# A change to a kernel

A Trainium2 kernel in raw Bass. Each change is traced through the code before it is run; then its result is given, and at the end why.

## The inputs

From the reference program:

~~~python
kernel_name = 'mk_hybrid_d2_jaxref_r8_569aa2'
~~~

The reference program's inputs, by name, type and shape:

~~~text
L0_attn_a_x: float32 [8, 512, 128]
L0_attn_a_ln_w: float32 [2, 128]
L0_attn_a_ln_b: float32 [2, 128]
L0_attn_a_W_in: float32 [2, 128, 512]
L0_attn_a_b_in: float32 [2, 512]
L0_attn_a_conv_w: float32 [2, 256, 4]
L0_attn_a_conv_b: float32 [2, 256]
L0_attn_a_W_xproj: float32 [2, 256, 96]
L0_attn_a_W_dt: float32 [2, 64, 256]
L0_attn_a_b_dt: float32 [2, 256]
L0_attn_a_A_log: float32 [2, 256, 16]
L0_attn_a_D: float32 [2, 256]
L0_attn_a_W_out: float32 [2, 256, 128]
L0_attn_a_b_out: float32 [2, 128]
L0_attn_a_Wg: float32 [256, 128]
L0_attn_a_bg: float32 [128]
L0_attn_a_Wv: float32 [256, 128]
L0_attn_a_bv: float32 [128]
L0_attn_b_Wq: float32 [128, 128]
L0_attn_b_bq: float32 [128]
L0_attn_b_Wk: float32 [128, 128]
L0_attn_b_bk: float32 [128]
L0_attn_b_Wv: float32 [128, 128]
L0_attn_b_bv: float32 [128]
L0_attn_b_Wo: float32 [128, 128]
L0_attn_b_bo: float32 [128]
L0_ffn_gate_w: float32 [128, 8]
L0_ffn_w1: float32 [8, 128, 256]
L0_ffn_b1: float32 [8, 256]
L0_ffn_ln1_g: float32 [8, 256]
L0_ffn_ln1_b: float32 [8, 256]
L0_ffn_w2: float32 [8, 256, 128]
L0_ffn_b2: float32 [8, 128]
L0_ffn_ln_g: float32 [128]
L0_ffn_ln_b: float32 [128]
L1_attn_a_Wq: float32 [128, 128]
L1_attn_a_Wk: float32 [128, 128]
L1_attn_a_Wv: float32 [128, 128]
L1_attn_a_Wg: float32 [128, 128]
L1_attn_a_Wo: float32 [128, 128]
L1_attn_a_gn_w: float32 [128]
L1_attn_a_gn_b: float32 [128]
L1_attn_b_wq: float32 [128, 32]
L1_attn_b_bq: float32 [32]
L1_attn_b_wqc: float32 [32, 0]
L1_attn_b_bqc: float32 [0]
L1_attn_b_wqr: float32 [128, 128]
L1_attn_b_bqr: float32 [128]
L1_attn_b_wkv: float32 [128, 32]
L1_attn_b_bkv: float32 [32]
L1_attn_b_wkr: float32 [128, 128]
L1_attn_b_bkr: float32 [128]
L1_attn_b_wkc: float32 [32, 0]
L1_attn_b_bkc: float32 [0]
L1_attn_b_wv: float32 [32, 128]
L1_attn_b_bv: float32 [128]
L1_attn_b_wo: float32 [128, 128]
L1_attn_b_bo: float32 [128]
L1_ffn_Wq: float32 [128, 128]
L1_ffn_Wk: float32 [128, 128]
L1_ffn_Wv: float32 [128, 128]
L1_ffn_Wo: float32 [128, 128]
L1_ffn_bo: float32 [128]
L1_ffn_Wr: float32 [128, 8]
L1_ffn_We1: float32 [8, 128, 512]
L1_ffn_be1: float32 [8, 512]
L1_ffn_We2: float32 [8, 512, 128]
L1_ffn_be2: float32 [8, 128]
L1_ffn_ln1_g: float32 [128]
L1_ffn_ln1_b: float32 [128]
L1_ffn_ln2_g: float32 [128]
L1_ffn_ln2_b: float32 [128]
~~~

## The kernel

This version passes the check below. Parts that the changes do not touch are left out, as marked.

~~~python
import concourse.bass as bass
from concourse import mybir
from contextlib import ExitStack
import numpy as np
FP32 = mybir.dt.float32
BF16 = mybir.dt.bfloat16
ALU = mybir.AluOpType
ACT = mybir.ActivationFunctionType
AXX = mybir.AxisListType.X
P = 128
T = 512
NT = T // P
SLOTS = 2
H = 16
# ... lines 15 to 18 left out
NS = 16
RK = 64
# ... lines 21 to 36 left out
WEIGHTS = [
    ("ln_w", 2), ("ln_b", 2), ("b_in", 8), ("conv_w", 4 * TAPS), ("conv_b", 4), ("b_dt", 4),
    ("A", 4 * NS), ("D", 4), ("b_out", 2), ("bg", 1), ("bv", 1), ("bq_lin", 1),
    ("b1", 2 * E), ("g1", 2 * E), ("be_ln1", 2 * E), ("be1", 4 * E),
    ("bqr", 1), ("bqr_rot", 1), ("bkr", 1), ("bkr_rot", 1), ("bkv", 1),
    ("W_in", 2 * 2 * DI), ("W_x", 2 * 2 * (RK + 2 * NS)), ("W_dt", 2 * DI), ("W_out", 2 * 2 * P),
# ... lines 43 to 52 left out
W_AT, W_WIDTH = layout(WEIGHTS)
ROWS = [
    ("lin_bk", P), ("lin_bv", P), ("lin_bo", P), ("ln_g", P), ("ln_be", P), ("gn_w", P), ("gn_b", P),
    ("f_bo", P), ("f_ln1g", P), ("f_ln1b", P), ("f_ln2g", P), ("f_ln2b", P), ("lat_bv", P), ("lat_bo", P),
]
R_AT, R_WIDTH = layout(ROWS)
CONSTS = [
    ("ident", P), ("anti", P), ("sel32", 2 * NS), ("sel8", E), ("mask_q", P), ("mask_k", P),
    ("blocks", P), ("block16", H), ("earlier", E * E), ("gamma_chunk", 1),
    ("k_decay", P), ("q_decay", P), ("decay", H * P),
# ... lines 63 to 68 stand in the diff
    "load": {"x_loaded": 16},
    "norm": NORM,
# ... lines 71 to 79 stand in the diff
                "bank0": 2, "bank1": NT, "bank2": NT, "bank3": 1},
    "moe0_first": {"hidden": 2, "bank0": 1, "bank1": 1, "bank2": 1},
    "moe0": {"hidden": 2, "bank0": 1, "bank1": 1, "bank2": 1, "bank3": 1},
    "moe0_out": {"var": 1, "rstd": 1, "added": 1, "bank0": 1, "bank3": 1},
    "linear": {"negative": 1, "elu": 1, "features": 1, "kv": 1, "context": 1, "bank0": 2, "bank1": 2,
               "bank2": 1, "bank3": 1},
    "project": {"bank2": 1, "bank3": 1},
    "ret_in": {"table": 32, "rotated": 2, "k_decayed": 1, "q_parts": 1, "k_parts": 1, "gate": 1, "q_decayed": 1,
               "entering": 1, "bank0": 2, "bank1": 2, "bank2": 2, "bank3": 2},
    "stack": {"ones": 1, "parts_out": 64, "stacked": 16 * 4 * len(RUNS)},
    "ret_head_first": {"bank0": 1},
    "ret_head": {"retained": 1, "bank0": 1},
    "ret_out": {"var": 1, "rstd": 1, "context": 1, "bank2": 1},
    "attn_in": {"q_parts": 1, "k_parts": 1, "bank0": 1, "bank1": 1, "bank2": 1},
    "lat_in": {"table": 32, "rotated": 2, "activated": 2, "q_parts": 1, "k_parts": 1, "bank0": 2, "bank1": 2,
               "bank2": 1, "bank3": 1},
    "row_max": {"bank0": 1, "bank1": 1, "bank2": 1, "bank3": 1},
    "max_rows": {"max_parts": 1, "max_out": 16, "max_stacked": 32, "bank0": 1},
    "attend_first": {"multiplied": 3, "bank1": 4},
    "attend": {"multiplied": 4, "bank1": 4},
    "attend_turn2": {"multiplied": 4, "gathered": 1, "bank1": 4, "bank2": 1},
    "attend_turn3": {"multiplied": 4, "gathered": 1, "bank1": 4, "bank3": 1},
    "attended": {"multiplied": 1, "gathered": 1, "context": 1, "bank3": 1},
    "moe1_in": {"var": 1, "rstd": 1, "normed": 1, "exped": 1, "above": 1, "exped_again": 1, "weighed": 1,
                "bank0": 1, "bank1": 1, "bank3": 1},
    "moe1_first": {"bank0": 2, "bank1": 2},
    "moe1": {"bank0": 2, "bank1": 2, "bank2": 1},
    "moe1_out": {"var": 1, "rstd": 1, "added": 1, "bank2": 1, "bank3": 1},
# ... lines 108 to 114 stand in the diff
    "moe1_in": (6, 8, 1), "moe1_first": 4, "moe1": (3.5, 3.5), "moe1_out": (5, 8), "store": 2, "rest": 5,
}
# ... lines 117 to 123 stand in the diff
    experts0 += [("moe0" if e else "moe0_first", e) for e in range(E)] + [("moe0_out", 0)]
    linear = [("norm", 0), ("linear", 0), ("project", ("lin_Wo", "lin_bo", 1.0, "X"))]
    retention = [("norm", 0), ("ret_in", 0), ("stack", 0)]
    retention += [("ret_head" if h else "ret_head_first", h) for h in range(H)]
    retention += [("ret_out", 0), ("project", ("ret_Wo", None, 0.5, "X"))]
    def attention(causal):
        part = [("stack", 0)] + [("row_max", (h, causal)) for h in range(H)] + [("max_rows", 0)]
        kinds = {0: "attend_first", 2: "attend_turn2", 4: "attend_turn3", 6: "attend_turn2"}
        part += [(kinds.get(a2, "attend"), (a2, causal)) for a2 in range(HP)]
        return part + [("attended", causal)]
    experts1 = [("norm", 0), ("attn_in", 0)] + attention(False) + [("project", ("f_Wo", "f_bo", 1.0, "W"))]
    experts1 += [("moe1_in", 0)] + [("moe1" if e else "moe1_first", e) for e in range(E)] + [("moe1_out", 0)]
    latent = [("norm", 0), ("lat_in", 0)] + attention(True) + [("project", ("lat_wo", "lat_bo", 1.0, "X"))]
# ... lines 137 to 156 left out
class Program:
    def __init__(self, nc, steps):
# ... lines 159 to 161 left out
        rest = [kind for kind, _ in steps].index("rest")
# ... lines 163 to 165 left out
        self.before = {}
# ... lines 167 to 173 left out
        self.names = sorted({name for kind, _ in steps for name in RAISES[kind]})
    def check(self):
        for part, slot, pos in self.before:
            kind, arg = self.steps[pos]
            for name, n in RAISES[kind].items():
                for key in (name, name + "_drained") if name[:4] == "bank" else (name,):
                    got = self.raised.get((part, slot, pos, key), 0)
                    assert got == n, (part, kind, arg, key, got, n)
class Cursor:
# ... lines 183 to 185 left out
    def sem(self, name):
        return self.prog.sems[name, self.slot]
    def nth(self, name, k=1):
        return self.base.get(name, 0) + k
    def past(self, name, back=0):
        assert self.base.get(name, 0) >= back
        return self.base.get(name, 0) - back
    def raises(self, name, by=1):
        self.count(name, by)
        return self.sem(name)
# ... lines 196 to 198 left out
    def filled(self, b):
        return self.prog.sems[f"filled{b}", self.slot]
    def drained(self, b):
        return self.prog.sems[f"drained{b}", self.slot]
    def fills(self, b):
        self.count(f"bank{b}")
        return self.filled(b)
    def drains(self, b):
        self.count(f"bank{b}_drained")
        return self.drained(b)
    def fill(self, b, j=0):
        return self.base.get(f"bank{b}", 0) + j + 1
    def fill_before(self, b, j=0):
        return self.fill(b, j) - 1
    def fill_past(self, b, back=0):
        assert self.base.get(f"bank{b}", 0) >= back
        return self.base.get(f"bank{b}", 0) - back
    def link(self, ins):
        self.own["n"] += 1
        ins.then_inc(self.own["sem"], 1)
        self.eng.wait_ge(self.own["sem"], self.own["n"])
def network(nc, x, wts, rows, consts, tables, out):
    steps = schedule()
    prog = Program(nc, steps)
    stack = ExitStack()
    with stack:
        def sb(name, shape, dt=FP32):
            return stack.enter_context(nc.sbuf_tensor(name, shape, dt))
        def dram(name, shape, dt):
            return nc.dram_tensor(name, shape, dt, kind="Internal").ap()
# ... lines 229 to 231 left out
        def w(name, lo=0, n=None):
            at, width = W_AT[name]
            return Wt[:, at + lo:at + (lo + n if n is not None else width)]
# ... lines 235 to 240 left out
        identb = sb("identb", [P, P], BF16)
        maskb = sb("maskb", [P, 2, P], BF16)
        half_ident = sb("half_ident", [P, 2, P], BF16)
        half_mask = sb("half_mask", [P, 2, P], BF16)
        selb = sb("selb", [3 * 2 * NS, 2 * NS], BF16)
        sel8b = sb("sel8b", [3 * E, E], BF16)
        G = sb("G", [P, E, P])
        ce = sb("ce", [P, E])
        half_bin = sb("half_bin", [P, 8])
# ... lines 250 to 256 stand in the diff
        small = [sb(f"small{s}", [P, 128]) for s in range(SLOTS)]
        arena = [sb(f"arena{s}", [P, ARENA]) for s in range(SLOTS)]
        doubles = [[stack.enter_context(nc.psum_tensor(f"bank{s}{k}", [P, 2 * T], FP32)) for k in range(2)]
                   for s in range(SLOTS)]
        banks = [[doubles[s][b // 2][:, (b % 2) * T:(b % 2 + 1) * T] for b in range(4)] for s in range(SLOTS)]
        def ar(s, at, n, dt=FP32):
            if dt is FP32:
                return arena[s][:, at:at + n]
            return arena[s][:, at:at + n // 2].bitcast(BF16)
# ... lines 266 to 271 left out
        def halves(ap):
            return ap.rearrange("p (h t) -> p h t", h=2)
        def over_tokens(ap):
            return ap.unsqueeze(1).to_broadcast([P, NT, ap.shape[1]])
        def bank(s, b):
            return banks[s][b]
        def both_banks(s, k, n):
            return doubles[s][k][:, :].rearrange("p (b t) -> p b t", b=2)[:, :, 0:n]
        setup_sems = {n: stack.enter_context(nc.semaphore(n)) for n in
# ... lines 281 to 283 left out
        barrier = {n: stack.enter_context(nc.semaphore(n)) for n in ("pair_done", "cleared", "left")}
        loop_sems = []
        for s in range(SLOTS):
            for name in prog.names:
                for full_name in ((f"filled{name[4:]}", f"drained{name[4:]}") if name[:4] == "bank" and name[4:].isdigit() else (name,)):
                    prog.sems[full_name, s] = stack.enter_context(nc.semaphore(f"{full_name}_{s}"))
                    loop_sems.append(prog.sems[full_name, s])
        chains = {n: {"sem": stack.enter_context(nc.semaphore(f"{n}_chain")), "n": 0}
                  for n in ("vector", "scalar", "gpsimd")}
        loop_sems += [c["sem"] for c in chains.values()]
        setup_chain = {"sem": setup_sems["vector_setup"], "n": 0}
        def run(eng, own, table, part):
# ... lines 296 to 298 left out
            for slot, pos, section in prog.order[part]:
                kind, arg = steps[pos]
                if kind in table and section == 0:
                    started[slot] = table[kind](Cursor(prog, eng, part, slot, pos, own), slot, arg)
                if kind in table and started[slot] is not None:
# ... lines 304 to 319 left out
        I = const("ident")
# ... lines 321 to 346 left out
        def residual_ready(c):
            kind = steps[c.pos - 1][0]
            if kind == "rest":
                if c.slot:
                    return
                kind = steps[c.pos - 2][0]
            if kind == "load":
                c.eng.wait_ge(c.sem("x_loaded"), c.past("x_loaded"))
            elif kind in ("moe0_out", "moe1_out"):
                c.eng.wait_ge(c.sem("added"), c.past("added"))
            else:
                c.eng.wait_ge(c.drained({"combine": 2, "project": 3}[kind]), c.fill_past({"combine": 2, "project": 3}[kind]))
        def norm_v(c, s, arg):
# ... lines 360 to 363 left out
        def norm_p(c, s, arg):
            norm_pool(c, s)
        def norm_t(c, s, arg):
            yield
            pe.wait_ge(c.sem("normed"), c.nth("normed"))
            pe.wait_ge(c.drained(0), c.fill_before(0))
            turn(c, s, W[s], 0, identity=I)
        def norm_s(c, s, arg):
            yield
            a.wait_ge(c.filled(0), c.fill(0))
            a.copy(WT[s][:, :], bank(s, 0)[:, :]).then_inc(c.drains(0), 1)
        XL, XC, SZ, DELTA, DX, BCP, BCT, BCR, RING = 0, 1024, 2048, 3072, 4096, 5120, 5376, 5568, 5824
        U2 = RING
        XPAD, ACC, THC, ZH, THZ, DTT = RING, RING + 1032, RING + 2056, RING + 3080, RING + 4104, RING + 5176
# ... lines 378 to 384 stand in the diff
        f = xl
        xpad = lambda s: ar(s, XPAD, 2 * 516).rearrange("p (h t) -> p h t", h=2)
        bct = lambda s: ar(s, BCT, NT * 3 * 32, BF16).rearrange("p (t k n) -> p t k n", t=NT, k=3)
        bcp = lambda s: ar(s, BCP, T, BF16)[0:96, :]
        def split3(c, src, parts, rest, drain=None):
            c.link(v.tensor_copy(parts[0], src))
            ins = v.tensor_tensor(rest, src, parts[0], ALU.subtract)
            if drain is None:
                c.link(ins)
            else:
                ins.then_inc(c.drains(drain[0]), 1)
# ... lines 396 to 399 left out
        def mamba_in_v(c, s, arg):
            v.wait_ge(c.sem("normed"), c.past("normed"))
# ... lines 402 to 404 left out
        def mamba_in_p(c, s, arg):
            norm_pool(c, s)
        def mamba_in_t(c, s, arg):
# ... lines 408 to 413 left out
        def mamba_in_s(c, s, arg):
            yield
            for d in range(2):
                a.wait_ge(c.filled(d), c.fill(d))
                a.activation(xl(s, d), bank(s, d)[:, :], ACT.Identity, bias=w("ln_b", d, 1),
                                     scale=w("ln_w", d, 1)).then_inc(c.drains(d), 1)
        def mamba_dir_t(c, s, d):
            pe.wait_ge(c.drained(0), c.fill_past(0))
            pe.wait_ge(c.drained(1), c.fill_past(1))
            for j in range(4):
                pe.wait_ge(c.drained(j), c.fill_before(j))
                pe.matmul(bank(s, j)[:, :], w("W_in", (d * 4 + j) * P, P), xl(s, d), start=True, stop=True).then_inc(c.fills(j), 1)
            yield
# ... lines 427 to 433 stand in the diff
            for t in range(NT):
                for h in range(2):
                    last = pe.matmul(bank(s, 1)[:, t * 32:(t + 1) * 32], ar(s, XC + h * T + t * P, P),
                                     w("W_x", (d * 2 + h) * 96 + RK, 32), start=h == 0, stop=h == 1)
            last.then_inc(c.fills(1), 1)
            pe.wait_ge(c.drained(0), c.fill(0, 1))
            for h in range(2):
                pe.wait_ge(c.drained(2 + h), c.fill_before(2 + h, 1))
                pe.matmul(bank(s, 2 + h)[:, :], w("W_dt", d * DI + h * P, P)[0:RK, :],
                                   ar(s, DTT, T)[0:RK, :], start=True, stop=True).then_inc(c.fills(2 + h), 1)
# ... lines 444 to 451 left out
        def mamba_dir_s(c, s, d):
            if d:
                a.wait_ge(c.sem("gated"), c.past("gated"))
            for h in range(2):
                a.wait_ge(c.filled(h), c.fill(h))
                a.activation(xpad(s)[:, h, TAPS - 1:PADW], bank(s, h)[:, :], ACT.Identity,
                                     bias=w("b_in", d * 4 + h, 1)).then_inc(c.drains(h), 1)
            for h in range(2):
                a.wait_ge(c.filled(2 + h), c.fill(2 + h))
                a.activation(ar(s, ZH + h * T, T), bank(s, 2 + h)[:, :], ACT.Identity,
                                     bias=half_bin[:, d * 4 + 2 + h:d * 4 + 3 + h], scale=0.5).then_inc(c.drains(2 + h), 1)
            a.wait_ge(c.drained(3), c.fill(3))
            a.activation(ar(s, THZ, 1024), ar(s, ZH, 1024), ACT.Tanh).then_inc(c.raises("gate_tanh"), 1)
            yield
# ... lines 466 to 472 stand in the diff
                                     bias=w("b_dt", d * 2 + h, 1)).then_inc(c.drains(2 + h), 1)
            a.wait_ge(c.drained(3), c.fill(3, 1))
            a.activation(ar(s, EA, 1024), ar(s, XB, 1024), ACT.Abs).then_inc(c.raises("minus_abs"), 1)
            yield
            a.wait_ge(c.sem("minus_abs"), c.nth("minus_abs"))
            a.activation(ar(s, EA, 1024), ar(s, EA, 1024), ACT.Exp, scale=-1.0).then_inc(c.raises("exp_abs"), 1)
            a.wait_ge(c.filled(1), c.fill(1, 2))
            a.copy(bcp(s), bank(s, 1)[0:96, 0:T // 2].bitcast(BF16)).then_inc(c.drains(1), 1)
            a.wait_ge(c.sem("one_plus"), c.nth("one_plus"))
            a.activation(ar(s, LW, 1024), ar(s, W1P, 1024), ACT.Ln).then_inc(c.raises("log"), 1)
        def mamba_dir_v(c, s, d):
            if d:
                v.wait_ge(c.sem("gated"), c.past("gated"))
            v.wait_ge(c.drained(1), c.fill(1))
            c.link(v.memset(xpad(s)[:, :, 0:TAPS - 1], 0.0))
            for k in range(TAPS):
                for h in range(2):
# ... lines 490 to 492 left out
                    if k == 0:
                        ins = v.tensor_scalar(acc, src, tap, w("conv_b", d * 2 + h, 1), ALU.mult, ALU.add)
                    else:
                        ins = v.scalar_tensor_tensor(acc, src, tap, acc, ALU.mult, ALU.add)
                if k < TAPS - 1:
                    c.link(ins)
            ins.then_inc(c.raises("conv"), 1)
# ... lines 500 to 504 left out
            v.scalar_tensor_tensor(ar(s, XC, 1024), ar(s, THC, 1024), 1.0, ar(s, ACC, 1024),
                                          ALU.add, ALU.mult).then_inc(c.raises("conv_out"), 1)
# ... lines 507 to 513 left out
            v.tensor_scalar(w1p, e, 1.0, None, ALU.add).then_inc(c.raises("one_plus"), 1)
            v.wait_ge(c.sem("one_plus"), c.nth("one_plus"))
            c.link(v.scalar_tensor_tensor(e, w1p, 1.0, e, ALU.subtract, ALU.subtract))
            v.wait_ge(c.sem("log"), c.nth("log"))
            c.link(v.scalar_tensor_tensor(delta, ar(s, XB, 1024), 0.0, lw, ALU.max, ALU.add))
            c.link(v.tensor_tensor(delta, delta, e, ALU.subtract))
            for n in range(2):
                v.memset(DA(s, n)[:, :, 0:1], 0.0)
            v.tensor_tensor(ar(s, DX, 1024), delta, ar(s, XC, 1024), ALU.mult).then_inc(c.raises("delta"), 1)
        def scan_t(c, s, arg):
# ... lines 524 to 533 stand in the diff
        def sum_states(c, s, n, back):
            pe.wait_ge(c.sem("state_c"), c.past("state_c", back - 1))
            for h in range(2):
                if n == 0:
                    pe.wait_ge(c.drained(2 + h), c.fill_before(2 + h))
                last = pe.matmul(bank(s, 2 + h)[:, :], I, BX(s, n)[:, h, :], start=n == 0, stop=n == NS - 1)
                if n == NS - 1:
                    last.then_inc(c.fills(2 + h), 1)
            if n < NS - 1:
                last.then_inc(c.raises("summed"), 1)
        def scan_s(c, s, arg):
            d, n = arg
            if n == 0:
                a.wait_ge(c.sem("delta"), c.past("delta"))
            if n >= 2:
                a.wait_ge(c.sem("state"), c.past("state", 1))
            for h in range(2):
# ... lines 551 to 577 stand in the diff
            sum_states(c, s, NS - 1, 1)
            yield
            pe.wait_ge(c.sem("gated"), c.nth("gated"))
            pe.wait_ge(c.drained(0), c.fill_before(0))
            for h in range(2):
                last = pe.matmul(bank(s, 0)[:, :], w("W_out", (d * 2 + h) * P, P), ar(s, DELTA + h * T, T),
                                 start=h == 0, stop=h == 1)
            last.then_inc(c.fills(0), 1)
        def mamba_out_v(c, s, d):
            y = ar(s, DELTA, 1024)
            for h in range(2):
                v.wait_ge(c.filled(2 + h), c.fill(2 + h))
                v.scalar_tensor_tensor(ar(s, DELTA + h * T, T), ar(s, XC + h * T, T), w("D", d * 2 + h, 1),
# ... lines 591 to 597 left out
        def combine_t(c, s, arg):
            pe.wait_ge(c.drained(0), c.fill_past(0))
# ... lines 600 to 611 left out
        def combine_s(c, s, arg):
            a.wait_ge(c.filled(0), c.fill(0))
            a.activation(ar(s, XPAD, T), bank(s, 0)[:, :], ACT.Tanh, bias=half_bg[:, 0:1], scale=0.5).then_inc(c.drains(0), 1)
        def combine_v(c, s, arg):
            v.wait_ge(c.drained(0), c.fill_past(0))
# ... lines 617 to 640 left out
        def per_expert(ap):
            return ap.unsqueeze(2).to_broadcast([P, NT, E])
        def router_v(c, s, logits, b, j, again):
# ... lines 644 to 650 left out
            mine = p.unsqueeze(3).to_broadcast([P, NT, E, E])
            other = p.unsqueeze(2).to_broadcast([P, NT, E, E])
# ... lines 653 to 689 left out
        def moe0_in_t(c, s, arg):
            pe.wait_ge(c.drained(0), c.fill_past(0))
# ... lines 692 to 711 left out
        def moe0_in_v(c, s, arg):
# ... lines 713 to 717 left out
            for t in range(NT):
                for k in range(2):
                    v.wait_ge(c.filled(1 + k), c.fill(1 + k, t))
                    v.tensor_tensor(prod(k), bank(s, 1 + k)[:, :].rearrange("p (e d) -> p e d", e=4),
                                            W[s][:, t, :].unsqueeze(1).to_broadcast([P, 4, P]), ALU.mult).then_inc(c.drains(1 + k), 1)
# ... lines 723 to 734 left out
        def moe0_in_s(c, s, arg):
# ... lines 736 to 738 left out
            a.copy(weightT(s), bank(s, 3)[0:E, :]).then_inc(c.drains(3), 1)
            yield
            a.wait_ge(c.filled(0), c.fill(0, 1))
            a.copy(rT(s), bank(s, 0)[0:3 * E, 0:T // 2].bitcast(BF16)).then_inc(c.drains(0), 1)
        def moe0_t(c, s, e):
            if e == 0:
                pe.wait_ge(c.drained(0), c.fill_past(0))
            pe.wait_ge(c.drained(0), c.fill_before(0))
            pe.matmul(bank(s, 0)[:, :], sel8b[0:3 * E, e:e + 1].to_broadcast([3 * E, P]), rT(s),
# ... lines 748 to 754 left out
        def moe0_second(c, s, e, back, j0):
            pe.wait_ge(c.sem("hidden"), c.past("hidden", back - 2))
# ... lines 757 to 762 left out
        def moe0_s(c, s, e):
            a.wait_ge(c.filled(0), c.fill(0))
            if e >= 2:
                a.wait_ge(c.drained(2), c.fill_past(2, 1))
            a.copy(rb(s, e), bank(s, 0)[:, :]).then_inc(c.drains(0), 1)
            if e >= 2:
                a.wait_ge(c.drained(3), c.fill_past(3))
# ... lines 770 to 773 left out
        def moe0_v(c, s, e):
            v.wait_ge(c.drained(0), c.fill(0))
            if e:
                v.wait_ge(c.sem("hidden"), c.past("hidden"))
# ... lines 778 to 784 left out
        def moe0_add(c, s, e, j0):
            v.wait_ge(c.filled(3), c.fill(3, j0))
            if e:
                v.wait_ge(c.drained(3), c.fill_past(3))
# ... lines 789 to 799 left out
        def flat(ap):
# ... lines 801 to 807 left out
        def moe0_out_v(c, s, arg):
# ... lines 809 to 811 left out
            v.tensor_tensor(flat(acc0(s)), flat(acc0(s)), bank(s, 0)[:, :], ALU.add).then_inc(c.drains(0), 1)
# ... lines 813 to 828 left out
        parts_dram = [[dram(f"parts{s}{k}", [2, 3, P // 2, T], BF16) for k in range(2)] for s in range(SLOTS)]
        max_dram = [dram(f"maxima{s}", [3 * H, T], BF16) for s in range(SLOTS)]
# ... lines 831 to 833 left out
        def project_t(c, s, arg):
            pe.wait_ge(c.sem("context"), c.past("context"))
# ... lines 836 to 845 left out
        def project_s(c, s, arg):
            a.wait_ge(c.filled(2), c.fill(2))
            a.copy(ar(s, CT, T), bank(s, 2)[:, :]).then_inc(c.drains(2), 1)
        def project_v(c, s, arg):
            dst = flat(X[s][:, :, :] if arg[3] == "X" else W[s][:, :, :])
# ... lines 851 to 858 left out
        def linear_t(c, s, arg):
            pe.wait_ge(c.drained(0), c.fill_past(0))
# ... lines 861 to 882 left out
        def linear_v(c, s, arg):
# ... lines 884 to 906 left out
            for b in range(2):
# ... lines 908 to 912 left out
                ins = v.tensor_tensor(context(s)[:, 2 * b:2 * b + 2, :].rearrange("p t (h d) -> p t h d", h=H),
                                      src[:, :, 0:P].rearrange("p t (h d) -> p t h d", h=H),
                                      rec.unsqueeze(3).to_broadcast([P, 2, H, HD]), ALU.mult)
                ins.then_inc(c.drains(b), 1)
# ... lines 917 to 925 left out
        def stack_p(c, s, arg):
            g.wait_ge(c.sem("normed"), c.past("normed"))
            g.memset(ar(s, KS, HP * T // 2), ONES_WORD).then_inc(c.raises("ones"), 1)
        def stack_y(c, s, arg):
            half = P // 2
            for n, (parts_at, at, name) in enumerate(((QP, QS, "q_parts"), (KP, KS, "k_parts"))):
                if n:
                    yield
                nc.sync.wait_ge(c.sem(name), c.past(name))
# ... lines 935 to 946 left out
        RC, RSN, RR, KD, KDT, RS = PROBS, PROBS + T, PROBS, PROBS + 2 * T, PROBS + 3 * T, PROBS + 3 * T + 384
        value = lambda s: ar(s, VA, T).rearrange("p (t d) -> p t d", t=NT)
        chunks = lambda ap: ap.rearrange("p (c n) -> p c n", c=NT)
        def tables_y(c, s, arg):
            nc.sync.wait_ge(c.sem("normed"), c.past("normed"))
            for k in range(2):
                nc.sync.dma_start(ar(s, RC + T * k, T), tables[arg + k, :, :]).then_inc(c.raises("table", 16), 16)
# ... lines 954 to 957 left out
        def rotary_v(c, s, biases):
            v.wait_ge(c.sem("table"), c.nth("table", 32))
            for n, dst in enumerate((QF, KF)):
                if n:
                    v.wait_ge(c.sem("rotated"), c.nth("rotated"))
                for k in range(2):
# ... lines 964 to 966 left out
                    if biases:
                        ins = v.scalar_tensor_tensor(out_ap, bank(s, b)[:, :], w(biases[b]), table, ALU.add, ALU.mult)
                    else:
                        ins = v.tensor_tensor(out_ap, bank(s, b)[:, :], table, ALU.mult)
                    ins.then_inc(c.drains(b), 1)
                    v.wait_ge(c.drained(b), c.fill(b))
                v.tensor_tensor(ar(s, dst, T), ar(s, TMP, T), ar(s, TMP2, T), ALU.add).then_inc(c.raises("rotated"), 1)
        def ret_in_t(c, s, arg):
            pe.wait_ge(c.drained(0), c.fill_past(0))
# ... lines 976 to 993 left out
        def ret_in_s(c, s, arg):
            a.wait_ge(c.filled(0), c.fill(0, 1))
            a.copy(flat(value(s)), bank(s, 0)[:, :]).then_inc(c.drains(0), 1)
            a.wait_ge(c.filled(1), c.fill(1, 1))
            a.copy(ar(s, CT, T), bank(s, 1)[:, :]).then_inc(c.raises("gate"), 1)
# ... lines 999 to 1001 left out
            a.copy(ar(s, KDT, 384), bank(s, 2)[:, 0:384]).then_inc(c.drains(2), 1)
        def ret_in_v(c, s, arg):
# ... lines 1004 to 1016 left out
            for k in range(3):
                src = bank(s, 3)[:, k * P:(k + 1) * P]
                dst = ar(s, RS + k * P, P)
                ins = v.tensor_tensor(dst, src, const("blocks"), ALU.mult)
                if k == 2:
                    ins.then_inc(c.drains(3), 1)
                    v.wait_ge(c.drained(3), c.fill(3, 1))
                else:
                    c.link(ins)
                if k:
                    ins = v.scalar_tensor_tensor(dst, ar(s, RS + (k - 1) * P, P), const("gamma_chunk"), dst, ALU.mult, ALU.add)
                    if k < 2:
                        c.link(ins)
                    else:
                        ins.then_inc(c.raises("entering"), 1)
        def ret_head_t(c, s, h):
            if h == 0:
                pe.wait_ge(c.sem("stacked"), c.past("stacked"))
                pe.wait_ge(c.sem("q_decayed"), c.past("q_decayed"))
                pe.wait_ge(c.sem("entering"), c.past("entering"))
# ... lines 1037 to 1048 left out
        def ret_values(c, s, h):
            pe.wait_ge(c.drained(0), c.fill_past(0))
# ... lines 1051 to 1058 left out
        def ret_head_v(c, s, h):
            if h >= 2:
                v.wait_ge(c.sem("retained"), c.past("retained", 0))
# ... lines 1062 to 1066 left out
        def ret_out_v(c, s, arg):
            groups = lambda ap: ap.rearrange("p (n d) -> p n d", d=HD)
            wide = lambda ap: ap.unsqueeze(2).to_broadcast([P, NT * H, HD])
# ... lines 1070 to 1082 left out
            for ins in ((row("gn_w"), ALU.mult), (row("gn_b"), ALU.add)):
                c.link(v.tensor_tensor(context(s), context(s), over_tokens(ins[0]), ins[1]))
# ... lines 1085 to 1090 left out
        def row_max_t(c, s, arg):
            h, causal = arg
            if h == 0:
                pe.wait_ge(c.sem("stacked"), c.past("stacked"))
# ... lines 1095 to 1113 left out
        def max_rows_v(c, s, arg):
            for b in range(4):
                v.wait_ge(c.drained(b), c.fill_past(b))
# ... lines 1117 to 1126 left out
        def max_rows_s(c, s, arg):
            a.wait_ge(c.filled(0), c.fill(0))
            a.copy(maxT(s), bank(s, 0)[0:3 * H, 0:T // 2].bitcast(BF16)).then_inc(c.drains(0), 1)
        def max_rows_y(c, s, arg):
# ... lines 1131 to 1138 left out
        pair_probs = lambda s, kt, n: halves(ar(s, PROBS + 2 * T * (kt % 2), 2 * T))[:, :, 0:n]
        def attend_t(c, s, arg):
            a2, causal = arg
            if a2 == 0:
                pe.wait_ge(c.sem("max_stacked"), c.past("max_stacked"))
# ... lines 1144 to 1184 left out
        def gather_s(c, s, g):
            a.wait_ge(c.sem("multiplied"), c.nth("multiplied", 1))
            if g >= 2:
                a.wait_ge(c.filled(2 + g % 2), c.fill_past(2 + g % 2))
            a.copy(gathered(s, g), bank(s, 2 + g % 2)[0:GROUP_ROWS, :]).then_inc(c.raises("gathered"), 1)
        def divide_v(c, s, g):
# ... lines 1191 to 1194 left out
            v.tensor_tensor(context(s)[:, :, 32 * g:32 * g + 32].rearrange("p t (h d) -> p t h d", h=4),
                                    src[:, :, :, 0:HD], rec.unsqueeze(3).to_broadcast([P, NT, 4, HD]), ALU.mult).then_inc(c.drains(2 + g % 2), 1)
        def attend_s(c, s, arg):
            a2, causal = arg
            for kt in range(NT):
                n = T - query_tiles(causal, kt)
                a.wait_ge(c.filled(1), c.fill(1, kt))
                if a2 and kt == 0:
                    a.wait_ge(c.sem("multiplied"), c.past("multiplied"))
# ... lines 1204 to 1216 left out
        def attended_t(c, s, causal):
            pe.wait_ge(c.drained(1), c.fill_past(1))
# ... lines 1219 to 1226 left out
        def attn_in_t(c, s, arg):
            pe.wait_ge(c.drained(0), c.fill_past(0))
# ... lines 1229 to 1250 left out
        def moe1_in_v(c, s, arg):
            v.wait_ge(c.drained(3), c.fill_past(3))
# ... lines 1253 to 1275 left out
        def moe1_in_s(c, s, arg):
            a.wait_ge(c.filled(0), c.fill(0))
            a.copy(ar(s, OT1, T), bank(s, 0)[:, :]).then_inc(c.drains(0), 1)
# ... lines 1279 to 1282 left out
            a.copy(weightT(s), bank(s, 3)[0:E, :]).then_inc(c.drains(3), 1)
# ... lines 1284 to 1290 left out
        def moe1_second(c, s, e):
            pe.wait_ge(c.drained(1), c.fill_past(1))
# ... lines 1293 to 1298 left out
        def moe1_s(c, s, e):
            if e >= 2:
                a.wait_ge(c.filled(2), c.fill_past(2))
# ... lines 1302 to 1308 left out
        def moe1_add(c, s, e):
            v.wait_ge(c.filled(2), c.fill(2))
            if e:
                v.wait_ge(c.drained(2), c.fill_past(2))
# ... lines 1313 to 1323 left out
        def moe1_out_v(c, s, arg):
# ... lines 1325 to 1327 left out
            v.tensor_tensor(flat(acc1(s)), flat(acc1(s)), bank(s, 3)[:, :], ALU.add).then_inc(c.drains(3), 1)
# ... lines 1329 to 1332 left out
        def lat_in_t(c, s, arg):
            pe.wait_ge(c.drained(0), c.fill_past(0))
# ... lines 1335 to 1353 left out
        def lat_in_v(c, s, arg):
            rotary_v(c, s, LATENT)
            yield
            yield
            v.memset(vaug(s)[:, :, :, HD:HD + 1], 1.0)
            v.wait_ge(c.filled(1), c.fill(1, 1))
            bias = row("lat_bv").rearrange("p (h d) -> p h d", h=H)
            v.tensor_tensor(vaug(s)[:, :, :, 0:HD], split_heads(bank(s, 1)[:, :]),
                                    bias.unsqueeze(1).to_broadcast([P, NT, H, HD]), ALU.add).then_inc(c.drains(1), 1)
            v.wait_ge(c.sem("rotated"), c.nth("rotated", 2))
            v.wait_ge(c.sem("activated"), c.nth("activated", 1))
            split_rows(c, s, ar(s, QF, T), QP, "q_parts")
# ... lines 1366 to 1377 stand in the diff
        SCALAR.update({"moe0_in": moe0_in_s, "moe0": moe0_s, "moe0_first": moe0_s})
        VECTOR.update({"project": project_v, "linear": linear_v, "ret_in": ret_in_v, "ret_head_first": ret_head_v,
                       "ret_head": ret_head_v, "ret_out": ret_out_v})
        POOL.update({"stack": stack_p, "ret_out": ret_out_p})
        TENSOR.update({"project": project_t, "linear": linear_t, "ret_in": ret_in_t, "ret_head_first": ret_head_t,
                       "ret_head": ret_head_t, "ret_out": ret_out_t})
        SCALAR.update({"project": project_s, "linear": linear_s, "ret_in": ret_in_s})
        VECTOR.update({"attn_in": attn_in_v, "lat_in": lat_in_v, "row_max": row_max_v, "max_rows": max_rows_v,
                       "attended": attended_v, "moe1_in": moe1_in_v, "moe1": moe1_v, "moe1_out": moe1_out_v})
        POOL.update({"moe1_in": moe1_in_p, "moe1_out": moe1_out_p})
        TENSOR.update({"attn_in": attn_in_t, "lat_in": lat_in_t, "row_max": row_max_t, "max_rows": max_rows_t,
                       "attended": attended_t, "moe1_in": moe1_in_t,
# ... lines 1390 to 1396 stand in the diff
        SCALAR["attended"] = attended_s
        VECTOR.update({"attend_turn2": attend_v, "attend_turn3": attend_v})
        setup = setup_sems
        PAIRS = x.shape[0]
        WEIGHT_LOADS = (3 + 2 * 2 * 2) * 16
        def half_stage(n, half):
            at = 1024 + (2 * n + half) * P
            return arena[0][:, at:at + P]
        ones = arena[0][:, 64:64 + P]
        b1_sq, sq_sum = arena[0][:, 16:32], arena[0][:, 32:40]
        b1_sum = arena[0][:, 40:48]
        w1T = arena[0][:, 256:512]
        block = stack.enter_context(nc.Block())
        @block.sync
        def _(sp):
            sp.dma_start(Ct[:, :], consts).then_inc(setup["weights_loaded"], 16)
            sp.dma_start(Wt[:, :], wts).then_inc(setup["weights_loaded"], 16)
            sp.dma_start(Rt[:, :], rows.to_broadcast([P, R_WIDTH])).then_inc(setup["weights_loaded"], 16)
            for n, name in enumerate(("ident", "mask_k")):
                at = C_AT[name][0]
                for half in range(2):
                    for copy in range(2):
                        sp.dma_start(half_stage(n, half)[64 * copy:64 * copy + 64, :],
                                     consts[64 * half:64 * half + 64, at:at + P]).then_inc(setup["weights_loaded"], 16)
            def transfers(part, pair, following):
                def load(c, s, arg):
# ... lines 1423 to 1429 left out
                run(sp, None, {"load": load, "store": store, "rest": rest, **SYNC}, part)
# ... lines 1431 to 1437 left out
        def _(pool):
            pool.memset(mhalf64[:, :], -0.5).then_inc(setup["mhalf_ready"], 1)
            pool.wait_ge(setup["mhalf_ready"], 1)
            run(pool, chains["gpsimd"], POOL, "enter")
            leave(pool)
            with pool.Fori(0, PAIRS - 1):
                run(pool, chains["gpsimd"], POOL, "pair")
                leave(pool)
            run(pool, chains["gpsimd"], POOL, "last")
        @block.scalar
        def _(act):
# ... lines 1449 to 1451 left out
            run(act, chains["scalar"], SCALAR, "enter")
            leave(act)
            with act.Fori(0, PAIRS - 1):
                run(act, chains["scalar"], SCALAR, "pair")
                leave(act)
            run(act, chains["scalar"], SCALAR, "last")
        @block.vector
        def _(dve):
# ... lines 1460 to 1467 left out
            v.tensor_copy(selb[:, :], const("sel32")[0:96, :])
# ... lines 1469 to 1481 left out
            v.tensor_tensor(w1, w1, mean.unsqueeze(2).to_broadcast([P, E, H0]), ALU.subtract).then_inc(setup["centred"], 1)
            dve.wait_ge(setup["w1_turned"], 1)
            v.scalar_tensor_tensor(w("b1").rearrange("p (e j) -> p e j", j=2), banks[0][0][:, 0:E].unsqueeze(2).to_broadcast([P, E, 2]), -1.0 / H0,
# ... lines 1485 to 1499 left out
            run(dve, chains["vector"], VECTOR, "enter")
            leave(dve)
            with dve.Fori(0, PAIRS - 1):
                run(dve, chains["vector"], VECTOR, "pair")
                leave(dve)
            run(dve, chains["vector"], VECTOR, "last")
        @block.tensor
        def _(ten):
# ... lines 1508 to 1530 left out
            run(ten, None, TENSOR, "enter")
            leave(ten)
            with ten.Fori(0, PAIRS - 1):
                run(ten, None, TENSOR, "pair")
                leave(ten)
            run(ten, None, TENSOR, "last")
# ... lines 1537 to 1549 left out
def _constants(np):
# ... lines 1551 to 1574 left out
    tables = np.stack([*rope(HD, P), *rope(P, P)]).astype(f)
    return packed, np.ascontiguousarray(tables[:, order, :])
def _weights(np, i):
    def halves(a):
        return a.reshape(2, P, -1).transpose(1, 0, 2)
    def per_dir(name, rows):
        a = i["L0_attn_a_" + name]
        return np.stack([a[d].reshape(-1, P).T for d in range(2)], 1) if rows else a
# ... lines 1583 to 1587 left out
    both = lambda a, fn: np.stack([fn(a[d]) for d in range(2)], 1)
    F0, F1, R, L, N = "L0_ffn_", "L1_ffn_", "L1_attn_a_", "L1_attn_b_", "L0_attn_b_"
    return {
        "ln_w": i[A + "ln_w"].T, "ln_b": i[A + "ln_b"].T, "b_in": both(i[A + "b_in"], col),
        "conv_w": both(i[A + "conv_w"], halves), "conv_b": both(i[A + "conv_b"], col),
        "b_dt": both(i[A + "b_dt"], col), "A": both(i[A + "A_log"], halves), "D": both(i[A + "D"], col),
# ... lines 1594 to 1598 left out
        "W_in": both(i[A + "W_in"], lambda a: a), "W_x": both(i[A + "W_xproj"], halves),
        "W_dt": both(i[A + "W_dt"], lambda a: a), "W_out": both(i[A + "W_out"], halves),
        "Wg": halves(i[A + "Wg"]), "Wv": halves(i[A + "Wv"]),
# ... lines 1602 to 1619 left out
def kernel(**inputs):
# ... lines 1621 to 1627 left out
    arrays = {
        "x": np.ascontiguousarray(x.reshape(x.shape[0] // SLOTS, SLOTS, T, P)),
# ... lines 1630 to 1634 left out
    ins = [nc.dram_tensor("in_" + n, a.shape, FP32, kind="ExternalInput").ap() for n, a in arrays.items()]
    out = nc.dram_tensor("out", arrays["x"].shape, FP32, kind="ExternalOutput").ap()
    network(nc, *ins, out)
    r = run_bass_kernel_spmd(nc, [{"in_" + n: a for n, a in arrays.items()}], core_ids=[0])
    return r.results[0]["out"].reshape(x.shape)
~~~

## The check

Each version is built for the chip and then run in the instruction-level simulator with its race detector on. The run must end, and the outputs must be finite and agree with the reference within bounds. A version can fail by a data race, a semaphore race, a deadlock, NaN or inf, wrong values, a read of memory that it has not written, or a refusal by the build. The simulator fills memory that was never written with NaN and refuses most reads of bytes that still belong to an earlier tile. The race detector takes semaphore waits and drains, with what follows from them, as order. Queue order serves between TensorE's matmuls and transposes, except in the row-tile case below; on another engine it does not order a compute instruction's write after an earlier compute instruction's read, whatever the distance. It also counts as data races, when nothing orders them, two engines on one PSUM bank and 32-partition quadrant, reads included; two matmuls from different row tiles of one tiling mode into one bank and quadrant; and two Pool instructions in which different Q7 cores both read or both write the same 16 partitions, the cores being counted from each operand's start partition. A wait on an engine's compute instruction covers its earlier compute instructions. Most reads of SBUF or PSUM bytes last written under another tensor's name are refused, padding included.

## Change 1, to the kernel above

~~~diff
--- before.py
+++ after.py
@@ -63,6 +63,7 @@
 ]
 C_AT, C_WIDTH = layout(CONSTS)
 TABLES = ("ret_cos", "ret_sin", "lat_cos", "lat_sin")
+SCANS = ("scan_first0", "scan_first1", "scan0", "scan1", "scan2")
 NORM = {"var": 1, "rstd": 1, "normed": 1, "bank0": 1}
 RAISES = {
     "rest": {},
@@ -71,9 +72,9 @@
     "mamba_in": {"var": 1, "rstd": 1, "normed": 1, "bank0": 1, "bank1": 1},
     "mamba_dir": {"gate_tanh": 1, "conv": 1, "conv_tanh": 1, "conv_out": 1,
                   "bc_parts": 1, "minus_abs": 1, "exp_abs": 1, "one_plus": 1, "log": 1, "delta": 1,
-                  "bank0": 2, "bank1": 3, "bank2": 2, "bank3": 2},
-    "scan": {"decay_ready": 1, "state": 1, "state_c": 1, "summed": 1, "bank0": 1, "bank1": 1},
-    "scan_first": {"decay_ready": 1, "state": 1, "state_c": 1, "bank0": 1, "bank1": 1},
+                  "rows_out": 16, "bank0": 2, "bank1": 3, "bank2": 2, "bank3": 2},
+    **{f"scan{k}": {"decay_ready": 1, "state": 1, "state_c": 1, "summed": 1, f"c_row{k}": 16, "bank0": 1} for k in range(3)},
+    **{f"scan_first{k}": {"decay_ready": 1, "state": 1, "state_c": 1, f"c_row{k}": 16, "bank0": 1} for k in range(2)},
     "mamba_out": {"summed": 1, "gated": 1, "bank0": 1, "bank2": 1, "bank3": 1},
     "combine": {"mixed": 1, "bank0": 1, "bank1": 1, "bank2": 1},
     "moe0_in": {"exped": 1, "weighed": 1, "expert_var": 1, "expert_root": 1, "root_parts": 1,
@@ -108,7 +109,7 @@
     "store": {"x_stored": 16},
 }
 LENGTH = {
-    "load": 2, "norm": (2.5, 3), "mamba_in": (2.5, 4), "mamba_dir": (11, 9, 8), "scan_first": (1.5, 1.5), "scan": (1.5, 1.5), "mamba_out": (6, 3), "combine": (4, 4),
+    "load": 2, "norm": (2.5, 3), "mamba_in": (2.5, 4), "mamba_dir": (11, 9, 8), **{kind: (1.5, 1.5) for kind in SCANS}, "mamba_out": (6, 3), "combine": (4, 4),
     "moe0_in": (19, 9, 6), "moe0_first": 4, "moe0": (2, 2), "moe0_out": (3.5, 7), "linear": (9, 4, 4), "project": (2, 3), "ret_in": (11, 6), "stack": (7, 7),
     "ret_head_first": 1.5, "ret_head": 1.5, "ret_out": (6, 13), "attn_in": 9, "lat_in": (6, 3, 6), "row_max": (1.2, 1.2), "max_rows": 6,
     "attend_first": (1.2, 1.8, 1.8, 1.8), "attend": (1.8, 1.8, 1.8, 1.8), "attend_turn2": (1.8, 1.8, 1.8, 2.4), "attend_turn3": (1.8, 1.8, 1.8, 2.4), "attended": 5,
@@ -117,7 +118,7 @@
 def schedule():
     mamba = [("norm", 0), ("mamba_in", 0)]
     for d in range(2):
-        mamba += [("mamba_dir", d)] + [("scan_first" if n < 2 else "scan", (d, n)) for n in range(NS)] + [("mamba_out", d)]
+        mamba += [("mamba_dir", d)] + [(f"scan_first{n}" if n < 2 else f"scan{n % 3}", (d, n)) for n in range(NS)] + [("mamba_out", d)]
     mamba += [("combine", 0)]
     steps = [("load", 0)] + mamba
     experts0 = [("norm", 0), ("moe0_in", 0)]
@@ -250,7 +251,7 @@
         half_bg = sb("half_bg", [P, 1])
         mhalf64 = sb("mhalf64", [P, NT * H])
         mhalf = mhalf64[:, 0:NT * E]
-        ARENA = 11968
+        ARENA = 12480
         X = [sb(f"X{s}", [P, NT, P]) for s in range(SLOTS)]
         W = [sb(f"W{s}", [P, NT, P]) for s in range(SLOTS)]
         WT = [sb(f"WT{s}", [P, T]) for s in range(SLOTS)]
@@ -378,7 +379,8 @@
         XB, EA, W1P, LW = RING, RING + 1024, RING + 2048, RING + 3072
         DA = lambda s, n: halves(ar(s, RING + 1024 * (n % 2), 1024))
         BX = lambda s, n: halves(ar(s, RING + 2048 + 1024 * (n % 3), 1024))
-        CB = lambda s, n: ar(s, RING + 5120 + 512 * (n % 2), 512)
+        CB = lambda s, n: ar(s, RING + 5120 + 512 * (n % 3), 512)
+        c_dram = [dram(f"c_rows{s}", [NS, T], FP32) for s in range(SLOTS)]
         LAG = 2
         u2 = lambda s: ar(s, U2, T).rearrange("p (t d) -> p t d", t=NT)
         xl = lambda s, d: ar(s, XL + T * d, T)
@@ -427,7 +429,7 @@
             pe.wait_ge(c.sem("conv_out"), c.nth("conv_out"))
             pe.wait_ge(c.drained(0), c.fill_before(0, 1))
             for h in range(2):
-                last = pe.matmul(bank(s, 0)[0:RK, :], w("W_x", (d * 2 + h) * 96, RK), ar(s, XC + h * T, T),
+                last = pe.matmul(bank(s, 0)[0:96, :], w("W_x", (d * 2 + h) * 96, 96), ar(s, XC + h * T, T),
                                  start=h == 0, stop=h == 1)
             last.then_inc(c.fills(0), 1)
             pe.wait_ge(c.drained(1), c.fill_before(1, 1))
@@ -466,7 +468,7 @@
             a.wait_ge(c.sem("conv"), c.nth("conv"))
             a.activation(ar(s, THC, 1024), ar(s, ACC, 1024), ACT.Tanh).then_inc(c.raises("conv_tanh"), 1)
             a.wait_ge(c.filled(0), c.fill(0, 1))
-            a.copy(ar(s, DTT, T)[0:RK, :], bank(s, 0)[0:RK, :]).then_inc(c.drains(0), 1)
+            a.copy(ar(s, DTT, T)[0:96, :], bank(s, 0)[0:96, :]).then_inc(c.drains(0), 1)
             for h in range(2):
                 a.wait_ge(c.filled(2 + h), c.fill(2 + h, 1))
                 a.activation(ar(s, XB + h * T, T), bank(s, 2 + h)[:, :], ACT.Identity,
@@ -524,10 +526,9 @@
             d, n = arg
             if n == 0:
                 pe.wait_ge(c.drained(1), c.fill_past(1))
-            for k in range(2):
-                pe.wait_ge(c.drained(k), c.fill_before(k))
-                pe.matmul(bank(s, k)[:, :], selb[0:96, k * NS + n:k * NS + n + 1].to_broadcast([96, P]),
-                                   bcp(s), start=True, stop=True).then_inc(c.fills(k), 1)
+            pe.wait_ge(c.drained(0), c.fill_before(0))
+            pe.matmul(bank(s, 0)[:, :], selb[0:96, n:n + 1].to_broadcast([96, P]),
+                      bcp(s), start=True, stop=True).then_inc(c.fills(0), 1)
             yield
             if n >= LAG:
                 sum_states(c, s, n - LAG, LAG)
@@ -551,27 +552,45 @@
                 last = a.activation(DA(s, n)[:, h, 1:T], ar(s, DELTA + h * T + 1, T - 1), ACT.Exp,
                                     scale=w("A", (d * 2 + h) * NS + n, 1))
             last.then_inc(c.raises("decay_ready"), 1)
-            a.wait_ge(c.filled(1), c.fill(1))
-            if n >= 2:
-                a.wait_ge(c.sem("state_c"), c.past("state_c", 1))
-            a.copy(CB(s, n), bank(s, 1)[:, :]).then_inc(c.drains(1), 1)
+        def c_rows_y(c, s, d):
+            yield
+            nc.sync.wait_ge(c.drained(0), c.fill(0, 1))
+            nc.sync.dma_start(c_dram[s], ar(s, DTT, T)[RK + NS:RK + 2 * NS, :]).then_inc(c.raises("rows_out", 16), 16)
+        def scan_y(c, s, arg):
+            d, n = arg
+            if n == 0:
+                nc.sync.wait_ge(c.sem("rows_out"), c.past("rows_out"))
+                nc.sync.wait_ge(c.filled(3), c.fill_past(3))
+                nc.sync.wait_ge(c.sem("conv_out"), c.past("conv_out"))
+            if n >= 3:
+                nc.sync.wait_ge(c.sem("state_c"), c.past("state_c", 2))
+            nc.sync.dma_start(CB(s, n), c_dram[s][n:n + 1, :].to_broadcast([P, T])).then_inc(c.raises(f"c_row{n % 3}", 16), 16)
         def scan_v(c, s, arg):
             d, n = arg
             if n == 0:
                 v.wait_ge(c.sem("delta"), c.past("delta"))
+                v.wait_ge(c.drained(1), c.fill_past(1))
+            else:
+                v.wait_ge(c.sem("state"), c.past("state"))
             v.wait_ge(c.filled(0), c.fill(0))
-            if n >= 3:
-                v.wait_ge(c.sem("summed"), c.past("summed", 0))
-            v.tensor_tensor(BX(s, n), halves(ar(s, DX, 1024)),
-                                    bank(s, 0)[:, :].unsqueeze(1).to_broadcast([P, 2, T]), ALU.mult).then_inc(c.drains(0), 1)
-            v.wait_ge(c.drained(0), c.fill(0))
-            v.wait_ge(c.sem("decay_ready"), c.nth("decay_ready"))
-            flat = ar(s, RING + 2048 + 1024 * (n % 3), 1024)
-            v.tensor_tensor_scan(flat, ar(s, RING + 1024 * (n % 2), 1024), flat, 0.0, ALU.mult, ALU.add).then_inc(c.raises("state"), 1)
+            for h in range(2):
+                ins = v.tensor_tensor(bank(s, 1)[:, :], ar(s, DX + h * T, T), bank(s, 0)[:, :], ALU.mult)
+                if h == 0:
+                    c.link(ins)
+                    v.wait_ge(c.sem("decay_ready"), c.nth("decay_ready"))
+                    if n >= 3:
+                        v.wait_ge(c.sem("summed"), c.past("summed", 0))
+                else:
+                    ins.then_inc(c.drains(0), 1)
+                    v.wait_ge(c.drained(0), c.fill(0))
+                ins = v.tensor_tensor_scan(BX(s, n)[:, h, :], DA(s, n)[:, h, :], bank(s, 1)[:, :], 0.0, ALU.mult, ALU.add)
+                if h == 0:
+                    c.link(ins)
+            ins.then_inc(c.raises("state"), 1)
         def scan_p(c, s, arg):
             d, n = arg
             g.wait_ge(c.sem("state"), c.nth("state"))
-            g.wait_ge(c.drained(1), c.fill(1))
+            g.wait_ge(c.sem(f"c_row{n % 3}"), c.nth(f"c_row{n % 3}", 16))
             g.tensor_tensor(BX(s, n), BX(s, n), CB(s, n).unsqueeze(1).to_broadcast([P, 2, T]), ALU.mult).then_inc(c.raises("state_c"), 1)
         def mamba_out_t(c, s, d):
             sum_states(c, s, NS - 2, 2)
@@ -1366,12 +1385,13 @@
             v.wait_ge(c.sem("q_parts"), c.nth("q_parts"))
             v.wait_ge(c.sem("activated"), c.nth("activated", 2))
             split_rows(c, s, ar(s, KF, T), KP, "k_parts")
-        VECTOR = {"norm": norm_v, "mamba_in": mamba_in_v, "mamba_dir": mamba_dir_v, "scan": scan_v, "scan_first": scan_v,
+        scans = lambda function: {kind: function for kind in SCANS}
+        VECTOR = {"norm": norm_v, "mamba_in": mamba_in_v, "mamba_dir": mamba_dir_v, **scans(scan_v),
                   "mamba_out": mamba_out_v, "combine": combine_v}
-        POOL = {"norm": norm_p, "mamba_in": mamba_in_p, "scan": scan_p, "scan_first": scan_p}
-        TENSOR = {"norm": norm_t, "mamba_in": mamba_in_t, "mamba_dir": mamba_dir_t, "scan": scan_t, "scan_first": scan_t,
+        POOL = {"norm": norm_p, "mamba_in": mamba_in_p, **scans(scan_p)}
+        TENSOR = {"norm": norm_t, "mamba_in": mamba_in_t, "mamba_dir": mamba_dir_t, **scans(scan_t),
                   "mamba_out": mamba_out_t, "combine": combine_t}
-        SCALAR = {"norm": norm_s, "mamba_in": mamba_in_s, "mamba_dir": mamba_dir_s, "scan": scan_s, "scan_first": scan_s, "combine": combine_s}
+        SCALAR = {"norm": norm_s, "mamba_in": mamba_in_s, "mamba_dir": mamba_dir_s, **scans(scan_s), "combine": combine_s}
         VECTOR.update({"moe0_in": moe0_in_v, "moe0": moe0_v, "moe0_first": moe0_v, "moe0_out": moe0_out_v})
         POOL.update({"moe0_in": moe0_in_p, "moe0_out": moe0_out_p})
         TENSOR.update({"moe0_in": moe0_in_t, "moe0": moe0_t, "moe0_first": moe0_t, "moe0_out": moe0_out_t})
@@ -1390,7 +1410,7 @@
                        "moe1_first": moe1_t, "moe1": moe1_t, "moe1_out": moe1_out_t})
         SCALAR.update({"lat_in": lat_in_s, "max_rows": max_rows_s,
                        "moe1_in": moe1_in_s, "moe1_first": moe1_s, "moe1": moe1_s})
-        SYNC = {"lat_in": lambda c, s, arg: tables_y(c, s, 2), "max_rows": max_rows_y, "stack": stack_y, "ret_in": lambda c, s, arg: tables_y(c, s, 0)}
+        SYNC = {"mamba_dir": c_rows_y, **scans(scan_y), "lat_in": lambda c, s, arg: tables_y(c, s, 2), "max_rows": max_rows_y, "stack": stack_y, "ret_in": lambda c, s, arg: tables_y(c, s, 0)}
         attend = {kind: attend_t for kind in ("attend_first", "attend_turn2", "attend_turn3", "attend")}
         TENSOR.update(attend)
         SCALAR.update({kind: attend_s for kind in attend})
~~~

### Trace

1. Hunks in order.
 - `SCANS` names five step kinds.
 - `RAISES`: `mamba_dir` gains `rows_out` 16. The scan kinds lose `bank1` and gain `c_row{k}` 16.
 - `LENGTH` and `schedule` use the new kinds.
 - `ARENA` goes from 11968 to 12480. `CB` rotates over 3 slots, and DRAM `c_dram` is new.
 - The W_x matmul and its copy to DTT widen from 64 to 96 rows.
 - `scan_t` fills bank 0 only, and `scan_s` loses the CB copy.
 - `c_rows_y` and `scan_y` are new on sync.
 - `scan_v` goes through bank 1 by halves, and `scan_p` waits on `c_row`.
 - The tables are updated, `SYNC` included.

2. Kinds and counts. n=0 and n=1 give `scan_first0` and `scan_first1`; n=2 gives `scan2`, n=3 `scan0`, n=15 `scan0`. The raised name is `c_row{n % 3}`, matching each kind. `summed` is raised once per step for n>=2, in `scan_t` through `sum_states(n-2)`. Bank 0 is filled once and drained once (h=1). Bank 1 is neither filled nor drained. `check` agrees on all of these.

3. Semaphore supply. The printed `RAISES` gives about 53 plain names plus 8 bank ones per slot, roughly 122. Eight are added, making 130, plus setup, barrier and chain semaphores. That is under the 256 on the core, of which some are reserved.

4. Arena addresses. RING = 5824. CB(0) = 10944..11456, CB(1) = 11456..11968, CB(2) = 11968..12480. The last ends exactly at `ARENA`. Growth is 2 KiB per slot and partition. The total cannot be formed from the printed lines, but the arenas are 99,840 bytes and the visible tensors add about 19 KiB, against about 208 KiB.

5. W_x operands. Each (d,h) block is 96 columns, in the order dt 64, B 16, C 16. The output is [96, 512] fp32, one bank. The ACT copy writes DTT partitions 0..95, and the W_dt matmul still reads `[0:RK]`. `RK + NS : RK + 2*NS` is 80..95, the C rows, written by that copy. `c_rows_y` waits `drained(0)` at `fill(0,1)`, which is that very copy. Its section 1 matches ACT's, both after one yield.

6. Can CB(0) be written while DTT (11000..11512) is still read? There are two readers. The outgoing DMA is covered by `rows_out` at its full 16. The W_dt matmuls are covered by `filled(3)` at `fill_past(3)`, the second bank 3 fill of `mamba_dir`, raised by the h=1 matmul. The h=0 matmul is earlier on TensorE, which completes in order. For n=1 and n=2 the sync queue has already passed those waits before issue. Closed.

7. THZ = 9928..10952 also meets CB(0) in 8 columns. Its vector reader is in left-out lines. The wait on `conv_out` covers every vector instruction before that increment. Lines 500 to 504, just before it, have room for the gate product, while the printed tail after it names w1p, e, lw and delta. The exact place is not printed, so this remains a residual risk and not a finding.

8. CB reuse. At step n, `state_c` base is n within the direction, and `past("state_c", 2)` is n-2: scans 0..n-3 are multiplied. For n=3 that is scan 0, the owner of CB(0); for n=15 it is scan 12. Pool had waited the full `c_row` of that scan, so only one DMA per `c_row` semaphore is in flight. The Trainium skill's DMA page warns that two DMAs in flight on one semaphore can satisfy a wait early; the rotation by three avoids it. Closed.

9. Second direction. c_row0 was last raised by n=15 and c_row1 by n=13. The new n=0 issues after `rows_out`, which follows the ACT copy, which follows `gated`, which follows the last sums and thus all of Pool's `state_c`. The same chain protects `c_dram` from being overwritten while row 15 is being read, and DTT against CB readers. DRAM reads follow the complete `rows_out`. Fine.

10. Bank 1 as vector scratch. Earlier users are the transposed parts and ACT's bcp copy, which raises `drained(1)`; n=0 waits `fill_past(1)`. In the trip, h=0 multiply writes bank 1 and is linked; its scan reads bank 1 and is linked; h=1 multiply writes it and raises `drained(0)`, waited; its scan raises `state`. Step n+1 begins with `state` at `past`, closing its write after that read. ACT no longer touches bank 1, and the slots have separate banks.

11. Does PE return to bank 1 too early, with only the old `drained(1)` count to wait on? `mamba_out_t` calls `sum_states(NS-1)`, which waits the last `state_c`, which follows Pool's wait on the last `state`. `mamba_dir_t` and `combine_t` come later on PE. Ordered.

12. Bank 0. Both halves read it, and the drain is attached to the second, so PE's next matmul also waits for the first. TensorE writes bank 0 while vector uses bank 1: distinct banks, so no collision.

13. BX and DA. Before the first BX write at n=3, `summed` base 1 is waited, i.e. sum 0; at n=15 base 13, i.e. sum 12. `decay_ready` precedes the h=0 scan and follows both exps. ACT's reuse of DA waits `state` past 1, raised after the h=1 scan. Splitting the scan keeps the values: the old flat form reset at column T because DA column 0 is zero, and each half now starts from 0.0.

14. Legality. The multiply takes SBUF DX and PSUM bank 0; the scan takes SBUF DA and PSUM bank 1. Each has one PSUM tensor input, within the limit of one that the Trainium skill's PSUM page gives, and the PSUM output is fp32. Pool touches SBUF only. The broadcast DMA repeats only its source.

15. Deadlock. The new sync waits are only on earlier steps, or on ACT in the same section of `mamba_dir`. Pool waits on sync in the same scan step, and that transfer depends on `state_c` of n-3. No cycle appears, provided the left-out `run` treats a finished generator as it must for other steps; `scan_y` returns None like `scan_s`.

16. Weighing. No fault was found. The riskiest access is the DMA into CB(0) over DTT and the tail of THZ; it is closed for DTT by `rows_out` and `filled(3)`, and for THZ by `nc.sync.wait_ge(c.sem("conv_out"), c.past("conv_out"))` if the gate product precedes it. The forecast is a pass.

Verdict before the run: it passes the check (chance of passing: 82 in 100).

### Result

The version passed the check. It also gave the right result on a Trainium2 chip.

## Why change 1 passed

A near version failed with a data race:

~~~text
RaceCondition: Single-core race (core 0)
WRITE(bank10) without proper synchronization with prior op READ(bank10) which is DVE instruction #98, but this WRITE is only synchronized with DVE instructions through #97.
Prior Instruction I-5027 : DVE TensorScalarPtr wait:S[decay_ready_1]>=1 out=[dt.float32@arena1_set+7872:[[12480, 128], [1, 512]]] in=[dt.float32@arena1_set+5824:[[12480, 128], [1, 512]], 0, dt.float32@bank10_set+512:[[1024, 128], [1, 512]]] op0=AluOpType.mult reverse0=False op1=AluOpType.add reverse1=False apply_transpose=False is_tensor_scalar_addr=False is_scalar_tensor_tensor=True is_tensor_tensor_scan=True negate_second_output=False 
[cut]
~~~

From that version to this one (the hunks that bear on the fault; 7 others are left out):

~~~diff
--- before.py
+++ after.py
@@ -570,4 +571,6 @@
                 v.wait_ge(c.sem("delta"), c.past("delta"))
                 v.wait_ge(c.drained(1), c.fill_past(1))
+            else:
+                v.wait_ge(c.sem("state"), c.past("state"))
             v.wait_ge(c.filled(0), c.fill(0))
             for h in range(2):
@@ -581,10 +584,12 @@
                     ins.then_inc(c.drains(0), 1)
                     v.wait_ge(c.drained(0), c.fill(0))
-                last = v.tensor_tensor_scan(BX(s, n)[:, h, :], DA(s, n)[:, h, :], bank(s, 1)[:, :], 0.0, ALU.mult, ALU.add)
-            last.then_inc(c.raises("state"), 1)
+                ins = v.tensor_tensor_scan(BX(s, n)[:, h, :], DA(s, n)[:, h, :], bank(s, 1)[:, :], 0.0, ALU.mult, ALU.add)
+                if h == 0:
+                    c.link(ins)
+            ins.then_inc(c.raises("state"), 1)
         def scan_p(c, s, arg):
             d, n = arg
             g.wait_ge(c.sem("state"), c.nth("state"))
-            g.wait_ge(c.sem("c_row"), c.nth("c_row", 16))
+            g.wait_ge(c.sem(f"c_row{n % 3}"), c.nth(f"c_row{n % 3}", 16))
             g.tensor_tensor(BX(s, n), BX(s, n), CB(s, n).unsqueeze(1).to_broadcast([P, 2, T]), ALU.mult).then_inc(c.raises("state_c"), 1)
         def mamba_out_t(c, s, d):
~~~

The easiest place to break is bank 1, which `scan_v` now uses as scratch for both halves. The h=0 `tensor_tensor_scan` reads `bank(s, 1)`, and the h=1 `tensor_tensor` then overwrites it from the same engine. By the check's stated rule, queue order on the Vector engine does not order a write after an earlier read. Here `if h == 0: c.link(ins)` after the scan makes the engine wait for that read before the h=1 multiply. `v.wait_ge(c.sem("state"), c.past("state"))` does the same between the h=1 scan and the next step's h=0 multiply.

The near version lacked both. Its message names DVE instruction #98, a scan reading `bank10_set+512` and `arena1_set+5824` and writing `arena1_set+7872`. That is slot 1, bank 1, DA and BX at n = 0, h = 0. The write was ordered only through #97, likely the h=0 multiply that was already linked. The message cuts off before naming the writer, which is likely the h=1 multiply.

The other new accesses are ordered too. `scan_y` waits for `rows_out` and `filled(3)` before CB covers DTT, and for `state_c` before a CB slot is reused. Each `c_row` semaphore has one DMA in flight, because Pool waits for scan n-3's row before the `state_c` increment that the next transfer needs.

The trace in hindsight. The forecast was right. Step 10 decided it: it names the linked h=0 scan and the `state` wait, the two orderings that the near version lacked. Step 16 called the DMA into CB(0) riskier, though the near run broke at bank 1. The semaphore count of 130, the CB, DTT and THZ ranges and the `state_c` and `summed` values all recount correctly.

Step 7 rested on left-out lines for the vector reader of THZ; the pass shows that no race was found there, without printing the reader. Step 15 leaned on the left-out `run`, and step 4 estimated space from partly hidden tensors; the completed build and run settle both.

To carry over. When a Vector loop reuses one PSUM bank as scratch, check for a semaphore wait or an explicit drain from each read to the next overwrite, both between the halves of one step and from the last half to the next step.
